# A change to a kernel

A Trainium2 kernel in raw Bass. Each change is traced through the code before it is run; then its result is given, and at the end why.

## The inputs

From the reference program:

~~~python
kernel_name = 'mk_sandwich_d2_jaxref_r8_e8e8c6'
~~~

The reference program's inputs, by name, type and shape:

~~~text
L0_attn_x: float32 [4, 512, 256]
L0_attn_W_in: float32 [1156, 256]
L0_attn_conv_w: float32 [640, 4]
L0_attn_conv_b: float32 [640]
L0_attn_A_log: float32 [4]
L0_attn_dt_bias: float32 [4]
L0_attn_D: float32 [4]
L0_attn_W_out: float32 [256, 512]
L0_ffn_W1: float32 [1024, 256]
L0_ffn_W2: float32 [256, 1024]
L0_ffn_W3: float32 [1024, 256]
L1_attn_memory: float32 [256, 128]
L1_attn_Wq: float32 [1024, 256]
L1_attn_Wk: float32 [1024, 128]
L1_attn_Wv: float32 [1024, 128]
L1_attn_Wo: float32 [256, 1024]
L1_attn_log_beta: float32 [8]
L1_attn_g_state: float32 [256]
L1_attn_b_state: float32 [256]
L1_attn_g_mem: float32 [128]
L1_attn_b_mem: float32 [128]
L1_ffn_ln1_w: float32 [256]
L1_ffn_ln2_w: float32 [256]
L1_ffn_kv_d_w: float32 [256, 64]
L1_ffn_q_d_w: float32 [256, 64]
L1_ffn_k_u_w: float32 [64, 128]
L1_ffn_v_u_w: float32 [64, 256]
L1_ffn_q_u_w: float32 [64, 128]
L1_ffn_rope_k_w: float32 [256, 128]
L1_ffn_rope_q_w: float32 [64, 128]
L1_ffn_o_w: float32 [256, 256]
L1_ffn_sh_gate: float32 [256, 128]
L1_ffn_sh_up: float32 [256, 128]
L1_ffn_sh_down: float32 [128, 256]
L1_ffn_r_gate: float32 [7, 256, 128]
L1_ffn_r_up: float32 [7, 256, 128]
L1_ffn_r_down: float32 [7, 128, 256]
L1_ffn_router_w: float32 [256, 7]
L1_ffn_router_b: float32 [7]
~~~

## The kernel

This version passes the check below. Parts that the changes do not touch are left out, as marked.

~~~python
from contextlib import ExitStack
import itertools
import numpy as np
import concourse.bass as bass
from concourse import mybir
F32 = mybir.dt.float32
BF16 = mybir.dt.bfloat16
ALU = mybir.AluOpType
ACT = mybir.ActivationFunctionType
AX = mybir.AxisListType
P = 128
B, S, D = 4, 512, 256
TPB = S // P
TILES = B * TPB
KD = D // P
# ... lines 16 to 21 left out
NHM, NMEM, MD = 8, 256, 128
KN = NMEM // P
STEPS = 3
# ... lines 25 to 40 left out
def norm_stats(dve, src, stats, mv):
    dve.bn_stats(stats, src)
    dve.drain()
    return dve.bn_aggr(mv, stats)
def load_block(nc, T):
    with nc.Block() as block:
        @block.gpsimd
        def _(pool):
# ... lines 49 to 51 left out
def layer0_block(nc, T, dram):
# ... lines 53 to 57 left out
    with ExitStack() as ctx:
# ... lines 59 to 63 left out
        bank = [ctx.enter_context(nc.psum_tensor(f"m_bank{i}", [P, 512], F32)) for i in range(8)]
# ... lines 65 to 111 left out
        ostats = sb("m_ostats", [P, 6])
        omv = sb("m_omv", [P, 2])
        ove = sb("m_ove", [P, 1])
        ors = sb("m_ors", [P, 1])
        onorm = sb("m_onorm", [P, D])
# ... lines 117 to 131 left out
        xnT_in_psum, xnT_ready = sem("m_xnT_in_psum"), sem("m_xnT_ready")
# ... lines 133 to 141 left out
        ms_ready, rms_ready, yz_ready, yzT_in_psum, yzT_ready, o_done, omv_ready, ors_ready, x_ready = (
            sem("m_" + n) for n in ("ms_ready", "rms_ready", "yz_ready", "yzT_in_psum", "yzT_ready", "o_done",
                                    "omv_ready", "ors_ready", "x_ready"))
# ... lines 145 to 149 left out
        f_o_done, f_omv_ready, f_ors_ready, f_x_ready = (sem("f_" + n) for n in (
            "o_done", "omv_ready", "ors_ready", "x_ready"))
# ... lines 152 to 162 left out
        def _(sp):
# ... lines 164 to 174 left out
        def _(dve):
# ... lines 176 to 184 left out
            def normed_rows(b):
# ... lines 186 to 188 left out
                for t in range(TPB):
                    last = dve.tensor_scalar(xn[:, t, :], X[:, b * TPB + t, :], mv[:, t, 0:1], rstd[:, t:t + 1],
                                             ALU.subtract, ALU.mult)
                last.then_inc(xn_ready, 1)
            def f_row_stats(f):
                dve.wait_ge(x_ready, at(f, TPB, TPB))
# ... lines 195 to 200 left out
            def f_normed_rows(f):
                dve.wait_ge(f_rstd_ready, f + 1)
                dve.wait_ge(xnT_in_psum, min(f + 2, B))
                for t in range(TPB):
                    last = dve.tensor_scalar(xn[:, t, :], X[:, f * TPB + t, :], f_mv[:, t, 0:1], f_rstd[:, t:t + 1],
                                             ALU.subtract, ALU.mult)
# ... lines 207 to 260 left out
            def f_stats_out(f, t):
# ... lines 262 to 264 left out
                norm_stats(dve, bank[t % 2][:, 0:D], f_ostats[:], f_omv[:, t, :]).then_inc(f_omv_ready, 1)
            def f_out(f, t):
# ... lines 267 to 269 left out
                dve.tensor_scalar(f_onorm[:], bank[t % 2][:, 0:D], f_omv[:, t, 0:1], f_ors[:, t:t + 1],
                                  ALU.subtract, ALU.mult)
                dve.drain()
                dve.tensor_tensor(X[:, f * TPB + t, :], X[:, f * TPB + t, :], f_onorm[:], ALU.add).then_inc(f_x_ready, 1)
            def chunk_sums(b, t):
# ... lines 275 to 285 left out
                dve.tensor_tensor(seg[:], cs, heads(cs_k[:]), ALU.subtract)
                dve.tensor_tensor(left[:], cs[:, :, P - 1], cs_k[:], ALU.subtract)
# ... lines 288 to 309 left out
            def chunk_stats(b, t):
                dve.wait_ge(o_done, at(b, TPB, t + 1))
                norm_stats(dve, bank[O][:, 0:D], ostats[:], omv[:]).then_inc(omv_ready, 1)
            def chunk_out(b, t):
                dve.wait_ge(ors_ready, at(b, TPB, t + 1))
                dve.tensor_scalar(onorm[:], bank[O][:, 0:D], omv[:, 0:1], ors[:, 0:1], ALU.subtract, ALU.mult)
                dve.drain()
                dve.tensor_tensor(X[:, b * TPB + t, :], X[:, b * TPB + t, :], onorm[:], ALU.add).then_inc(x_ready, 1)
# ... lines 318 to 380 left out
        def _(pool):
# ... lines 382 to 413 left out
            def out_rstd(b, t):
                pool.wait_ge(omv_ready, at(b, TPB, t + 1))
                pool.tensor_tensor(ove[:], omv[:, 1:2], T["eps"][:, 0:1], ALU.add)
                pool.drain()
                pool.tensor_tensor(ors[:], ove[:], T["half_neg"][:, 0:1], ALU.pow).then_inc(ors_ready, 1)
# ... lines 419 to 454 left out
            while span < HT:
# ... lines 456 to 458 left out
                last = pool.tensor_tensor(o[:, :, 1, :], a[:, :, 0, :], a[:, :, 1, :], ALU.subtract)
# ... lines 460 to 466 left out
        def _(act):
            act.wait_ge(T["s_small"], 16 * len(LOAD_SMALL))
            act.activation(neg_a[:], col("A_log"), ACT.Exp).then_inc(a_ready, 1)
            def columns(b):
# ... lines 471 to 473 left out
                last.then_inc(xnT_ready, 1)
# ... lines 475 to 530 left out
            def weights(b, j):
                if b:
                    return
                act.wait_ge(had_done, j + 1)
                act.activation(w2h[:, 2 * j:2 * j + 2, :], bank[j % 2][:], ACT.Copy,
                               scale=float(HID) ** -0.5).then_inc(w2h_ready, 1)
            def cycle(b):
# ... lines 538 to 567 left out
                weights(b, 0)
# ... lines 569 to 572 left out
                weights(b, 1)
                gate_square(b, 3)
                chunk_columns(b, 2)
                weights(b, 2)
                chunk_columns(b, 3)
                weights(b, 3)
# ... lines 579 to 584 left out
        def _(pe):
# ... lines 586 to 600 left out
            def project_steps(b):
                pe.wait_ge(xnT_ready, b + 1)
# ... lines 603 to 607 left out
            def project_conv(b, *js):
                for j in js:
# ... lines 610 to 613 left out
                    elif j >= 4:
# ... lines 615 to 645 left out
            def f_rows(f, t):
# ... lines 647 to 650 left out
                elif t >= 2:
                    pe.wait_ge(f_x_ready, at(f, TPB, t - 1))
                for j in range(HT):
                    last = pe.matmul(bank[t % 2][:, 0:D], hidden[j][:, t * P:(t + 1) * P], w2h[:, j, :],
                                     start=j == 0, stop=j == HT - 1)
                last.then_inc(f_o_done, 1)
            def weights(j):
                if j == 0:
                    pe.wait_ge(fly_ready, 1)
                elif j >= 2:
                    pe.wait_ge(w2h_ready, j - 1)
                pe.matmul(bank[j % 2][:], had[:], fly[:, 2 * j:2 * j + 2, :], start=True, stop=True).then_inc(had_done, 1)
            def chunk_front(b, t):
# ... lines 664 to 667 left out
                elif t == 3:
# ... lines 669 to 702 left out
            def chunk_columns(b, t):
# ... lines 704 to 706 left out
                elif t == 1:
# ... lines 708 to 713 left out
            def chunk_out(b, t):
                pe.wait_ge(yzT_ready, at(b, TPB, t + 1))
                if b or t:
                    pe.wait_ge(x_ready, at(b, TPB, t))
                for n in range(DI // P):
                    last = pe.matmul(bank[O][:, 0:D], yzT[:, n, :], w_out[:, n, :], start=n == 0,
                                     stop=n == DI // P - 1)
                last.then_inc(o_done, 1)
            def fill(b, t):
                if b == 0:
                    weights(t)
# ... lines 725 to 769 left out
def join_block(nc, T):
    X, ident, vec, w1, w3, fly, G1, G2, G3 = (T[n] for n in ("X", "ident", "vec", "w1", "w3", "fly", "G1", "G2", "G3"))
# ... lines 772 to 778 left out
    with ExitStack() as ctx:
# ... lines 780 to 783 left out
        bank = [ctx.enter_context(nc.psum_tensor(f"w_bank{i}", [P, 512], F32)) for i in range(8)]
# ... lines 785 to 802 left out
        gate_done, up_done, gate_ready, hidden_ready, o_done, omv_ready, ors_ready, x_ready = (
            sem("j_" + n) for n in ("gate_done", "up_done", "gate_ready", "hidden_ready", "o_done", "omv_ready", "ors_ready",
                                    "x_ready"))
        products = [(G, h) for h in range(NHM) for G in (G1, G2, G3)]
# ... lines 807 to 814 left out
        def _(dve):
# ... lines 816 to 822 left out
            def f_normed_rows():
                dve.wait_ge(f_rstd_ready, 1)
                for t in range(TPB):
                    last = dve.tensor_scalar(xn[:, t, :], X[:, first + t, :], f_mv[:, t, 0:1], f_rstd[:, t:t + 1],
                                             ALU.subtract, ALU.mult)
# ... lines 828 to 836 left out
            def memory_rows():
                dve.wait_ge(rstd_ready, 1)
                for r in range(KN):
                    last = dve.tensor_scalar(mn[:, r, :], memory[:, r, :], mv[:, r, 0:1], rstd[:, r:r + 1], ALU.subtract,
# ... lines 841 to 855 left out
            def f_stats_out(t):
                dve.wait_ge(o_done, t + 1)
                norm_stats(dve, bank[out_bank(t)][:, 0:D], f_ostats[:], f_omv[:, t, :]).then_inc(omv_ready, 1)
            def f_out(t):
                dve.wait_ge(ors_ready, t + 1)
                dve.tensor_scalar(f_onorm[:], bank[out_bank(t)][:, 0:D], f_omv[:, t, 0:1], f_ors[:, t:t + 1],
                                  ALU.subtract, ALU.mult)
                dve.drain()
                dve.tensor_tensor(X[:, first + t, :], X[:, first + t, :], f_onorm[:], ALU.add).then_inc(x_ready, 1)
# ... lines 865 to 885 left out
        def _(pool):
# ... lines 887 to 901 left out
        def _(act):
# ... lines 903 to 941 left out
        def _(pe):
# ... lines 943 to 964 left out
            def product(n):
# ... lines 966 to 969 left out
                elif n >= 4:
                    pe.wait_ge(dve_out if n % 2 else act_out, (n - 4) // 2 + 1)
                for piece in range(2):
                    lhs = (wq if G is G1 else VT)[:, h, piece * P:(piece + 1) * P]
                    rhs = wo[:, h, :] if G is G3 else KT[:, h, :]
                    last = pe.matmul(bank[g_bank(n)][:, piece * NMEM:(piece + 1) * NMEM], lhs, rhs, start=True, stop=True)
                last.then_inc(g_done, 1)
            def f_rows(t):
                if t == 0:
                    pe.wait_ge(hidden_ready, HT)
                for j in range(HT):
                    last = pe.matmul(bank[out_bank(t)][:, 0:D], hidden[j][:, t * P:(t + 1) * P], w2h[:, j, :],
# ... lines 982 to 997 left out
            keys_and_values(1)
            pair(2)
            keys_and_values(2)
            pair(3)
            keys_and_values(3)
            for j in range(4, HT):
                pair(j)
                product(2 * j - 8)
                product(2 * j - 7)
            for t in range(TPB):
                f_rows(t)
                product(8 + 2 * t)
                product(9 + 2 * t)
            for n in range(16, len(products)):
                product(n)
WARM = (1, 1, 1, 1)
DVE_HEADS = (0, 1, 2, 3, 4)
POOL_HEADS = (5, 6, 7)
DVE_CLIPS = ((), (), (), (3,))
FIRST_SLOT, LAST_SLOT = -4, TILES * STEPS - 1 + 8
NPAIR = NHM // 2
PASSES = 4
LANES = 4
UNITS = TILES * STEPS
TOP = 8
class Unit:
    def __init__(self, m):
        self.m, self.live = m, 0 <= m < UNITS
        self.lane, self.step = m % LANES, m // LANES % STEPS
        self.tile = m // (LANES * STEPS) * LANES + self.lane
        self.first, self.last = self.step == 0, self.step == STEPS - 1
def memory_block(nc, T, dram):
    X, ident, vec, G1, G2, G3 = (T[n] for n in ("X", "ident", "vec", "G1", "G2", "G3"))
    col = lambda name, k: vec[:, VEC[name][0] + k:VEC[name][0] + k + 1]
    with ExitStack() as ctx:
        def sb(name, shape, dt=F32):
            return ctx.enter_context(nc.sbuf_tensor(name, shape, dt))
        def sem(name):
            return ctx.enter_context(nc.semaphore("r_" + name))
        bank = ctx.enter_context(nc.psum_tensor("r_bank", [P, 8, 512], F32))
# ... lines 1038 to 1043 stand in the diff
        wT = sb("r_wT", [P, LANES, NHM, KN, P])
        top = sb("r_top", [P, LANES, NHM, TOP])
        PAD = TOP // 2
        fold = [sb(f"r_fold{i}", [P, LANES, 2 * NHM, PAD + TOP]) for i in range(3)]
        mean8 = sb("r_mean8", [P, LANES, NHM, TOP])
        room = sb("r_room", [P, LANES, NHM, TOP])
        back = sb("r_back", [P, LANES, NHM, TOP])
        neg8 = sb("r_neg8", [P, LANES, NHM])
        inv_k = sb("r_inv_k", [P, NHM, TOP])
        neg_inv_k = sb("r_neg_inv_k", [P, NHM, TOP])
        inv_n = sb("r_inv_n", [P, NHM])
        moments = sb("r_moments", [P, LANES, NHM, 3])
        spread = sb("r_spread", [P, LANES, NHM])
        meansq = sb("r_meansq", [P, LANES, NHM])
        s2 = sb("r_s2", [P, LANES, NHM])
        root = sb("r_root", [P, LANES, NHM])
        inv = sb("r_inv", [P, LANES, NHM])
        shift = sb("r_shift", [P, LANES, NHM])
        stats = sb("r_stats", [P, LANES, 6])
        mv = sb("r_mv", [P, LANES, 2])
        var2 = sb("r_var2", [P, LANES])
        rstd = sb("r_rstd", [P, LANES])
        xn = sb("r_xn", [P, 2, D])
        xnT = sb("r_xnT", [P, 2, KD, P])
        ostats = sb("r_ostats", [P, 6])
        omv = sb("r_omv", [P, 2])
        ove = sb("r_ove", [P, 1])
        ors = sb("r_ors", [P, 1])
        onorm = sb("r_onorm", [P, D])
        one_eps = sb("r_one_eps", [P, 1])
        eps_sq = sb("r_eps_sq", [P, 1])
        ready = sem("ready")
        stats_ready, rstd_ready, xn_ready, xnT_in_psum, xnT_ready = (sem(n) for n in (
            "stats_ready", "rstd_ready", "xn_ready", "xnT_in_psum", "xnT_ready"))
        scores_done, top_ready, centred, squared, sum2, sum4, sum8, mean_ready, msq_ready, gap_ready, room_ready = (
            sem(n) for n in ("scores_done", "top_ready", "centred", "squared", "sum2", "sum4", "sum8", "mean_ready",
                             "msq_ready", "gap_ready", "room_ready"))
        clear_ready, troot_ready, back_ready, bound_ready, start_ready = (sem(n) for n in (
            "clear_ready", "troot_ready", "back_ready", "bound_ready", "start_ready"))
        clipped, dve_clipped, moments_ready, inv_ready, s2_ready, root_ready, shift_ready = (
            [sem(f"{n}{k}") for k in range(PASSES)] for n in (
                "clipped", "dve_clipped", "moments_ready", "inv_ready", "s2_ready", "root_ready", "shift_ready"))
        dve_weights, pool_weights, wT_in_psum, wT_ready = (sem(n) for n in (
# ... lines 1087 to 1092 stand in the diff
            return a.tile * per + n
        def of_unit(a, per=1, n=1):
            return a.m * per + n
        @block.sync
        def _(sp):
            for name in LOAD_MOE:
                sp.dma_start(T[name][:], dram[name]).then_inc(T["s_moe"], 16)
            for name in LOAD_EXP:
                sp.dma_start(T[name][:], dram[name]).then_inc(T["s_exp"], 16)
        @block.vector
        def _(dve):
            def tile_stats(a):
                if not (a.live and a.first):
                    return
                dve.bn_stats(stats[:, a.lane, :], X[:, a.tile, :])
                dve.drain()
                dve.bn_aggr(mv[:, a.lane, :], stats[:, a.lane, :]).then_inc(stats_ready, 1)
            def tile_rows(a):
                if not (a.live and a.first):
                    return
                dve.wait_ge(rstd_ready, of_tile(a))
                if a.tile >= 2:
                    dve.wait_ge(xnT_in_psum, a.tile - 1)
                dve.tensor_scalar(xn[:, a.tile % 2, :], X[:, a.tile, :], mv[:, a.lane, 0:1], rstd[:, a.lane:a.lane + 1],
                                  ALU.subtract, ALU.mult).then_inc(xn_ready, 1)
            def largest(a, *heads):
                if not a.live:
                    return
                for h in heads:
                    if h % 2 == 0:
                        dve.wait_ge(scores_done, of_unit(a, NPAIR, h // 2 + 1))
                    last = dve.max(top[:, a.lane, h, :], scores[:, h, :])
                    if h == NHM - 1:
                        last.then_inc(top_ready, 1)
            def clear(a):
                if not a.live:
                    return
                dve.wait_ge(room_ready, of_unit(a))
                dve.tensor_scalar(room[:, a.lane], room[:, a.lane], 0.0, None, ALU.max).then_inc(clear_ready, 1)
            def bound(a):
                if not a.live:
                    return
                dve.wait_ge(back_ready, of_unit(a))
                dve.tensor_tensor(back[:, a.lane], back[:, a.lane], fold[0][:, a.lane, 0:NHM, PAD:], ALU.min)
                dve.drain()
                dve.tensor_reduce(neg8[:, a.lane], back[:, a.lane], AX.X, ALU.max, negate=True).then_inc(bound_ready, 1)
            def clip(a, k, *heads):
                if not a.live:
                    return
                dve.wait_ge(shift_ready[k - 1], of_unit(a))
                for h in heads:
                    last = dve.tensor_scalar(u[a.lane][:, h, :], u[a.lane][:, h, :], shift[:, a.lane, h:h + 1], 0.0,
                                             ALU.add, ALU.max)
                    if h % 2:
                        last.then_inc(dve_clipped[k], 1)
            def take_moments(a, k, *pairs):
                if not a.live:
                    return
                for p in pairs:
                    if p in DVE_CLIPS[k]:
                        dve.wait_ge(dve_clipped[k], of_unit(a, len(DVE_CLIPS[k]), DVE_CLIPS[k].index(p) + 1))
                    else:
                        dve.wait_ge(clipped[k], of_unit(a, NPAIR - len(DVE_CLIPS[k]), p + 1 - sum(q < p for q in DVE_CLIPS[k])))
                    last = dve.bn_stats(moments[:, a.lane, 2 * p:2 * p + 2, :].rearrange("p two c -> p (two c)"),
                                        u[a.lane][:, 2 * p:2 * p + 2, :].rearrange("p two n -> p n two"))
                    if p == NPAIR - 1:
                        last.then_inc(moments_ready[k], 1)
            def invert(a, k):
                if not a.live:
                    return
                dve.wait_ge(moments_ready[k], of_unit(a))
                dve.reciprocal(inv[:, a.lane], means(a)).then_inc(inv_ready[k], 1)
            def weights(a, *heads):
                if not a.live:
                    return
                dve.wait_ge(shift_ready[PASSES - 1], of_unit(a))
                for h in heads:
                    dve.tensor_scalar(u[a.lane][:, h, :], u[a.lane][:, h, :], shift[:, a.lane, h:h + 1], 0.0, ALU.add,
                                      ALU.max).then_inc(dve_weights, 1)
            def out_stats(a):
# ... lines 1173 to 1184 stand in the diff
                dve.drain()
                for t in range(TPB):
                    dve.bn_stats(T["e_stats"][:, t, :], X[:, t, :])
                dve.drain()
                for t in range(TPB):
                    last = dve.bn_aggr(T["e_mv"][:, t, :], T["e_stats"][:, t, :])
                last.then_inc(T["s_e_stats"], 1)
            def first_batch_rows():
                dve.wait_ge(T["s_e_rms"], 1)
                for t in range(TPB):
                    last = dve.tensor_scalar(T["e_xr"][:, t, :], X[:, t, :], T["e_mv"][:, t, 0:1],
                                             T["e_rms"][:, t:t + 1], ALU.subtract, ALU.mult)
                last.then_inc(T["s_e_xr"], 1)
            for n in range(FIRST_SLOT, LAST_SLOT + 1):
                if n == LAST_SLOT - 3:
                    first_batch_stats()
                if n == LAST_SLOT - 1:
                    first_batch_rows()
                largest(Unit(n - 4), 6, 7)
                take_moments(Unit(n - 5), 1, 0)
                invert(Unit(n - 6), 2)
                take_moments(Unit(n - 5), 1, 1, 2)
                weights(Unit(n - 7), 1, 2)
                tile_rows(Unit(n - 2))
                take_moments(Unit(n - 5), 1, 3)
                invert(Unit(n - 5), 1)
                weights(Unit(n - 7), 3)
                take_moments(Unit(n - 6), 3, 0)
# ... lines 1213 to 1218 stand in the diff
                clip(Unit(n - 6), 3, 7)
                take_moments(Unit(n - 6), 3, 2, 3)
                out_stats(Unit(n - 8))
                take_moments(Unit(n - 4), 0, 0)
                invert(Unit(n - 6), 3)
                take_moments(Unit(n - 4), 0, 1)
                take_moments(Unit(n - 5), 2, 0)
                out_norm(Unit(n - 8))
                take_moments(Unit(n - 4), 0, 2)
                largest(Unit(n - 3), 0, 1)
                take_moments(Unit(n - 4), 0, 3)
                weights(Unit(n - 6), 0)
                largest(Unit(n - 3), 2, 3)
                take_moments(Unit(n - 5), 2, 1)
                invert(Unit(n - 4), 0)
                take_moments(Unit(n - 5), 2, 2)
                largest(Unit(n - 3), 4)
                take_moments(Unit(n - 5), 2, 3)
                largest(Unit(n - 3), 5)
        @block.gpsimd
        def _(pool):
            pool.memset(one_eps[:], 1.0 + EPS)
            pool.memset(eps_sq[:], EPS * EPS)
            pool.memset(inv_n[:], 1.0 / NMEM)
            for k in range(TOP):
                pool.memset(inv_k[:, :, k:k + 1], 1.0 / (k + 1))
                pool.memset(neg_inv_k[:, :, k:k + 1], -1.0 / (k + 1))
            for f in fold:
                pool.memset(f[:, :, :, 0:PAD], 0.0)
            pool.drain()
            def tile_rstd(a):
                if not (a.live and a.first):
                    return
                v = var2[:, a.lane:a.lane + 1]
                pool.wait_ge(stats_ready, of_tile(a))
                pool.tensor_tensor(v, mv[:, a.lane, 1:2], one_eps[:], ALU.mult)
                pool.drain()
                pool.tensor_tensor(v, v, eps_sq[:], ALU.add)
                pool.drain()
                pool.tensor_tensor(rstd[:, a.lane:a.lane + 1], v, T["half_neg"][:, 0:1], ALU.pow).then_inc(rstd_ready, 1)
            def centre(a):
                if not a.live:
                    return
                pool.wait_ge(top_ready, of_unit(a))
                pool.tensor_tensor(fold[0][:, a.lane, 0:NHM, PAD:], top[:, a.lane],
                                   top[:, a.lane, :, 0:1].to_broadcast([P, NHM, TOP]), ALU.subtract).then_inc(centred, 1)
            def square(a):
# ... lines 1266 to 1268 left out
                pool.wait_ge(centred, of_unit(a))
                pool.tensor_tensor(fold[0][:, a.lane, NHM:, PAD:], y, y, ALU.mult).then_inc(squared, 1)
            def running_sum(a, i):
# ... lines 1272 to 1276 left out
                pool.wait_ge(done, of_unit(a))
                pool.tensor_tensor(to[:, a.lane, :, PAD:], src[:, a.lane, :, PAD:],
                                   src[:, a.lane, :, PAD - back_by:PAD + TOP - back_by], ALU.add).then_inc(made, 1)
            def mean_and_gap(a):
                if not a.live:
                    return
                pool.wait_ge(sum8, of_unit(a))
# ... lines 1284 to 1286 left out
            def mean_square(a):
                if not a.live:
                    return
                pool.wait_ge(mean_ready, of_unit(a))
                pool.tensor_tensor(back[:, a.lane], mean8[:, a.lane], mean8[:, a.lane], ALU.mult).then_inc(msq_ready, 1)
            def add_gap(a):
                if not a.live:
                    return
                pool.wait_ge(msq_ready, of_unit(a))
                pool.tensor_tensor(room[:, a.lane], room[:, a.lane], back[:, a.lane], ALU.add).then_inc(gap_ready, 1)
            def add_room(a):
                if not a.live:
                    return
                pool.wait_ge(gap_ready, of_unit(a))
                pool.tensor_tensor(room[:, a.lane], room[:, a.lane], inv_k[:], ALU.add).then_inc(room_ready, 1)
            def step_back(a):
                if not a.live:
                    return
                pool.wait_ge(troot_ready, of_unit(a))
                pool.tensor_tensor(back[:, a.lane], mean8[:, a.lane], room[:, a.lane], ALU.subtract).then_inc(back_ready, 1)
            def start(a):
                if not a.live:
                    return
                pool.wait_ge(bound_ready, of_unit(a))
                pool.tensor_tensor(shift[:, a.lane], neg8[:, a.lane], top[:, a.lane, :, 0], ALU.subtract).then_inc(start_ready, 1)
            def second_moment(a, k):
                if not a.live:
                    return
                pool.wait_ge(moments_ready[k], of_unit(a))
# ... lines 1316 to 1319 left out
            def newton(a, k):
                if not a.live:
                    return
                pool.wait_ge(root_ready[k], of_unit(a))
                pool.tensor_tensor(spread[:, a.lane], root[:, a.lane], s2[:, a.lane], ALU.subtract)
                pool.wait_ge(inv_ready[k], of_unit(a))
                pool.drain()
                pool.tensor_tensor(shift[:, a.lane], spread[:, a.lane], inv[:, a.lane], ALU.mult).then_inc(shift_ready[k], 1)
            def weights(a, *heads):
                if not a.live:
                    return
                pool.wait_ge(shift_ready[PASSES - 1], of_unit(a))
                for h in heads:
                    pool.tensor_scalar(u[a.lane][:, h, :], u[a.lane][:, h, :], shift[:, a.lane, h:h + 1], 0.0, ALU.add,
                                       ALU.max).then_inc(pool_weights, 1)
            def out_rstd(a):
                if not (a.live and a.last):
                    return
                pool.wait_ge(ostats_ready, of_tile(a))
                pool.tensor_tensor(ove[:], omv[:, 1:2], T["eps"][:, 0:1], ALU.add)
                pool.drain()
                pool.tensor_tensor(ors[:], ove[:], T["half_neg"][:, 0:1], ALU.pow).then_inc(ors_ready, 1)
            def first_batch_norms():
                var, rstd, rms, mv = (T["e_" + n] for n in ("var", "rstd", "rms", "mv"))
                eps, half_neg = T["eps"][:, 0:TPB], T["half_neg"][:, 0:TPB]
                pool.wait_ge(T["s_e_stats"], 1)
                pool.tensor_tensor(var[:], mv[:, :, 1], eps, ALU.add)
                pool.drain()
                pool.tensor_tensor(rstd[:], var[:], half_neg, ALU.pow)
                pool.drain()
                pool.tensor_tensor(var[:], rstd[:], rstd[:], ALU.mult)
                pool.drain()
                pool.tensor_tensor(var[:], var[:], mv[:, :, 1], ALU.mult)
                pool.drain()
                pool.tensor_tensor(var[:], var[:], eps, ALU.add)
                pool.drain()
                pool.tensor_tensor(rms[:], var[:], half_neg, ALU.pow)
                pool.drain()
                pool.tensor_tensor(rms[:], rms[:], rstd[:], ALU.mult).then_inc(T["s_e_rms"], 1)
            for n in range(FIRST_SLOT, LAST_SLOT + 1):
                if n == LAST_SLOT - 3:
                    first_batch_norms()
                add_room(Unit(n - 3))
                second_moment(Unit(n - 4), 1)
                step_back(Unit(n - 3))
                newton(Unit(n - 4), 1)
                start(Unit(n - 3))
                second_moment(Unit(n - 5), 3)
# ... lines 1368 to 1378 stand in the diff
                running_sum(Unit(n - 2), 0)
                running_sum(Unit(n - 2), 1)
                newton(Unit(n - 4), 2)
                running_sum(Unit(n - 2), 2)
                mean_and_gap(Unit(n - 2))
                mean_square(Unit(n - 2))
                add_gap(Unit(n - 2))
        @block.scalar
        def _(act):
            def tile_columns(a):
                if not (a.live and a.first):
                    return
                act.wait_ge(xnT_in_psum, of_tile(a))
                if a.tile >= 2:
                    before = Unit(a.m - 2 if a.tile % LANES >= 2 else a.m - 2 - LANES * (STEPS - 1))
                    act.wait_ge(scores_done, of_unit(before, NPAIR, NPAIR))
                for i in range(KD):
                    last = act.activation(xnT[:, a.tile % 2, i, :], bank[:, ROWS, i * P:(i + 1) * P], ACT.Identity,
                                          scale=col("g_state", i), bias=col("b_state", i))
                last.then_inc(xnT_ready, 1)
            def bound_root(a):
                if not a.live:
                    return
                act.wait_ge(clear_ready, of_unit(a))
                act.activation(room[:, a.lane], room[:, a.lane], ACT.Sqrt).then_inc(troot_ready, 1)
            def clip(a, k, *heads):
                if not a.live:
                    return
                if k:
                    act.wait_ge(shift_ready[k - 1], of_unit(a))
                else:
                    act.wait_ge(start_ready, of_unit(a))
                for h in heads:
                    last = act.activation(u[a.lane][:, h, :], u[a.lane][:, h, :] if k else scores[:, h, :], ACT.Relu,
                                          bias=shift[:, a.lane, h:h + 1])
                    if h % 2:
                        last.then_inc(clipped[k], 1)
            def newton_root(a, k):
                if not a.live:
                    return
                act.wait_ge(s2_ready[k], of_unit(a))
                act.activation(root[:, a.lane], s2[:, a.lane], ACT.Sqrt, scale=1.0 / NMEM).then_inc(root_ready[k], 1)
            def columns(a, *pairs):
                if not a.live:
                    return
                if a.first and a.tile >= LANES and 0 in pairs:
                    act.wait_ge(out_done, of_tile(a) - LANES)
                for p in pairs:
                    act.wait_ge(wT_in_psum, of_unit(a, NPAIR, p + 1))
                    act.activation(wT[:, a.lane, 2 * p:2 * p + 2, :, :], bank[:, TB + p % 2, :], ACT.Square).then_inc(wT_ready, 1)
# ... lines 1429 to 1440 left out
                clip(Unit(n + 1), 1, 4, 5, 6, 7)
                tile_columns(Unit(n + 3))
                clip(Unit(n - 0), 3, 0, 1, 2)
                columns(Unit(n - 1), 0)
                clip(Unit(n - 0), 3, 3, 4)
                bound_root(Unit(n + 2))
                clip(Unit(n - 0), 3, 5)
                newton_root(Unit(n + 1), 1)
                columns(Unit(n - 1), 1)
                clip(Unit(n + 1), 2, 0)
        @block.tensor
        def _(pe):
            def tile_transpose(a):
                if not (a.live and a.first):
                    return
                pe.wait_ge(xn_ready, of_tile(a))
                if a.tile:
                    pe.wait_ge(xnT_ready, a.tile)
                for i in range(KD):
                    last = pe.transpose(bank[:, ROWS, i * P:(i + 1) * P], xn[:, a.tile % 2, i * P:(i + 1) * P], ident[:])
                last.then_inc(xnT_in_psum, 1)
            def score(a, *pairs):
                if not a.live:
                    return
                for p in pairs:
                    if a.first:
                        pe.wait_ge(xnT_ready, of_tile(a))
                    else:
                        pe.wait_ge(wT_ready, of_unit(Unit(a.m - LANES), NPAIR, p + 1))
                    if a.m:
                        pe.wait_ge(clipped[0], of_unit(Unit(a.m - 1), NPAIR, p + 1))
                    for h in (2 * p, 2 * p + 1):
                        for i in range(2):
                            lhs = xnT[:, a.tile % 2, i, :] if a.first else wT[:, a.lane, h, i, :]
                            last = pe.matmul(scores[:, h, :], lhs, (G1 if a.first else G2)[:, h, i, :], start=i == 0, stop=i == 1)
                    last.then_inc(scores_done, 1)
            def transpose(a, *pairs):
                if not a.live:
                    return
# ... lines 1480 to 1491 stand in the diff
                                            ident[:])
                    last.then_inc(wT_in_psum, 1)
            def output(a, *pairs):
                if not (a.live and a.last):
# ... lines 1496 to 1506 stand in the diff
            for n in range(FIRST_SLOT, LAST_SLOT + 1):
                score(Unit(n + 2), 0, 1, 2, 3)
                output(Unit(n - 2), 0, 1)
                transpose(Unit(n - 1), 0)
                output(Unit(n - 2), 2)
                tile_transpose(Unit(n + 4))
                transpose(Unit(n - 1), 1)
                output(Unit(n - 2), 3)
                transpose(Unit(n - 1), 2, 3)
def experts_block(nc, T, out):
    X, ident, vec = T["X"], T["ident"], T["vec"]
    kvq_d, k_pe, q_pe, rk_pe, halves = (T[n] for n in ("kvq_d", "k_pe", "q_pe", "rk_pe", "halves"))
    cos_t, sin_t, v_u, o_w = (T[n] for n in ("cos_t", "sin_t", "v_u", "o_w"))
    router, before = T["router"], T["before"]
    gate, up, down = T["gate"], T["up"], T["down"]
    col = lambda name, k: vec[:, VEC[name][0] + k:VEC[name][0] + k + 1]
    HA = HDA + 1
    SLOT = 32
    LOOKS = [[(3, 0)], [(2, 0), (0, 3 * P)], [(1, 0)]]
    NL = 4 * len(LOOKS)
    TURNS = [(3, 0), (3, 1), (3, 2), (3, 3), (2, 0), (2, 1), (2, 2), (0, 0), (1, 0), (1, 1)]
    NT = len(TURNS)
    TURNED = (4, 8, 10)
    SEEN = (4, 4, 4, 4, 8, 8, 8, 8, 12, 12)
    P_AT = [4 * P + 3 * P, 8 * P, 4 * P, 0]
    P_COLS = 10 * P
    PARTS = [("k", 0), ("q", 0), ("k", 1), ("q", 1)]
    NP = len(PARTS)
    HALF = HDA // 4
    SWAP = [r if r % HDA < HDA // 2 else r + HALF if r % HDA < HDA // 2 + HALF else r - HALF for r in range(SLOT)]
    t_users, t_use = [], {}
    def t_take(a, g, r, name, count):
        t_use[a, g, r] = len(t_users)
        t_users.append((name, count))
    def t_turns(a, g, *rs):
        for r in rs:
            t_take(a, g, r, "copied", (a * NG + g) * NT + r + 1)
    def t_values(a, g):
        t_take(a, g, "values", "ot", a * NG + g + 1)
# ... lines 1546 to 1559 left out
    with ExitStack() as ctx:
# ... lines 1561 to 1565 left out
        bank = [banks[:, i, :] for i in range(8)]
        LOOK, TURN, GATE, UP = 0, 4, 6, 7
        stats, mv, rstd, var, rms, xr = (T["e_" + n] for n in ("stats", "mv", "rstd", "var", "rms", "xr"))
        ostats = sb("e_ostats", [P, TPB, 6])
        omv = sb("e_omv", [P, TPB, 2])
        orstd = sb("e_orstd", [P, TPB])
        x0 = sb("e_x0", [P, TPB, D])
        h_rows = [sb(f"e_h_rows{i}", [P, TPB, D]) for i in range(2)]
# ... lines 1574 to 1597 left out
        AO = sb("e_AO", [P, TPB, D])
        AOT = sb("e_AOT", [P, KD, S])
        act_gate = sb("e_act_gate", [P, 2, S])
        squares = act_gate[:].rearrange("p a (t d) -> p (a t) d", d=D)
# ... lines 1602 to 1612 left out
        names = ("zeros", "stats", "rms", "xr", "xT_in_psum", "xT", "lat_done", "lat", "a_done", "parts", "rot", "kq", "qt",
                 "v_done", "v", "look", "take", "exp", "tr", "copied", "pv_done", "ot", "o_rows", "ao", "aot_in_psum", "aot",
                 "proj_done", "h", "ms", "r3", "hn", "hT_in_psum", "hT", "logits_done", "logits", "expl", "gate_done",
                 "up_done", "act_gate", "gated", "hidden", "down_done", "acc", "ostats", "orstd", "x_out")
# ... lines 1617 to 1633 left out
        def _(dve):
# ... lines 1635 to 1642 left out
            def rms_rows(b):
# ... lines 1644 to 1648 left out
                for t in range(TPB):
                    last = dve.tensor_scalar(xr[:, t, :], X[:, b * TPB + t, :], mv[:, t, 0:1], rms[:, t:t + 1],
                                             ALU.subtract, ALU.mult)
                last.then_inc(R["xr"], 1)
            def normed_rows(b):
                for t in range(TPB):
                    dve.tensor_scalar(x0[:, t, :], X[:, b * TPB + t, :], mv[:, t, 0:1], rstd[:, t:t + 1], ALU.subtract,
# ... lines 1656 to 1728 left out
            def combine(b, e, half):
                dve.wait_ge(R["down_done"], at(b, NEXP * 2, e * 2 + half + 1))
                for t in (2 * half, 2 * half + 1):
                    share = 1.0 / 16.0 if e == 0 else w[:, t, e - 1:e]
                    last = dve.scalar_tensor_tensor(h_rows[b % 2][:, t, :], bank[down_bank(b, half)][:, t % 2 * D:(t % 2 + 1) * D],
                                                    share, h_rows[b % 2][:, t, :], ALU.mult, ALU.add)
                last.then_inc(R["acc"], 1)
            def out_stats(b):
                dve.wait_ge(R["acc"], at(b, NEXP * 2, NEXP * 2))
                for t in range(TPB):
                    dve.bn_stats(ostats[:, t, :], h_rows[b % 2][:, t, :])
                dve.drain()
                for t in range(TPB):
                    last = dve.bn_aggr(omv[:, t, :], ostats[:, t, :])
                last.then_inc(R["ostats"], 1)
            def out_rows(b):
                dve.wait_ge(R["orstd"], b + 1)
                rows_b = h_rows[b % 2]
                for t in range(TPB):
                    dve.tensor_scalar(rows_b[:, t, :], rows_b[:, t, :], omv[:, t, 0:1], orstd[:, t:t + 1], ALU.subtract,
                                      ALU.mult)
                dve.drain()
                for t in range(TPB):
                    last = dve.tensor_tensor(X[:, b * TPB + t, :], X[:, b * TPB + t, :], rows_b[:, t, :], ALU.add)
                last.then_inc(R["x_out"], 1)
            def middle(b):
                more = b + 1 < B
                if b >= 0:
                    for t in range(TPB):
                        if t % 2 == 0:
                            dve.wait_ge(R["proj_done"], at(b, 2, t // 2 + 1))
                        dve.tensor_tensor(h_rows[b % 2][:, t, :], x0[:, t, :], bank[2 + t // 2][:, t % 2 * D:(t % 2 + 1) * D],
# ... lines 1761 to 1774 left out
            def overlap(b):
                a, work = b + 1, b >= 0
                for g in range(NG):
# ... lines 1778 to 1801 left out
                    if work and b and g == 2:
                        out_rows(b - 1)
# ... lines 1804 to 1815 left out
            def experts(b):
                for e in range(NEXP):
# ... lines 1818 to 1825 left out
                    if e == 1:
                        out_rows(b - 1)
# ... lines 1828 to 1835 left out
            out_rows(B - 1)
        @block.sync
        def _(sp):
# ... lines 1839 to 1843 left out
        def _(pool):
# ... lines 1845 to 1874 left out
            def out_norm(b):
                pool.wait_ge(R["ostats"], b + 1)
                pool.tensor_tensor(var[:], omv[:, :, 1], eps, ALU.add)
# ... lines 1878 to 1896 left out
        def _(act):
# ... lines 1898 to 1905 left out
            def values(b):
                if b == 0:
                    act.wait_ge(R["zeros"], 1)
                for n in range(2):
                    act.wait_ge(R["v_done"], at(b, 2, n + 1))
                    for t in range(2):
                        last = act.activation(V[:, 2 * n + t, :, 0:HDA],
                                              bank[4 + n][:, t * D:(t + 1) * D].rearrange("p (h c) -> p h c", c=HDA),
                                              ACT.Copy)
                    last.then_inc(R["v"], 1)
            def attended(b):
                for n in range(2):
                    act.wait_ge(R["aot_in_psum"], at(b, 2, n + 1))
                    for t in (2 * n, 2 * n + 1):
                        last = act.activation(AOT[:, :, t * P:(t + 1) * P],
                                              bank[n][:, t % 2 * D:(t % 2 + 1) * D].rearrange("p (k q) -> p k q", k=KD),
                                              ACT.Copy)
                    last.then_inc(R["aot"], 1)
            def mean_squares(b):
                for t in range(TPB):
                    act.wait_ge(R["h"], at(b, TPB, t + 1))
                    act.activation(squares[:, t, :], h_rows[b % 2][:, t, :], ACT.Square, scale=float(D) ** -0.5,
# ... lines 1928 to 2033 left out
        def _(pe):
            pe.wait_ge(T["s_moe"], 16 * len(LOAD_MOE))
            pe.wait_ge(T["s_exp"], 16 * len(LOAD_EXP))
            def keep_clock(o, count):
                for _ in range(count):
# ... lines 2039 to 2055 left out
            def values(b):
                pe.wait_ge(R["lat"], b + 1)
                for n in range(2):
                    for t in (2 * n, 2 * n + 1):
                        last = pe.matmul(bank[4 + n][:, t % 2 * D:(t % 2 + 1) * D], lat[:, t * P:(t + 1) * P], v_u[:],
                                         start=True, stop=True)
                    last.then_inc(R["v_done"], 1)
            def keys_or_queries(b, n):
# ... lines 2064 to 2068 left out
                elif n == 0 and b >= 2:
# ... lines 2070 to 2085 left out
            def project(b):
                for n in range(2):
                    pe.wait_ge(R["aot"], at(b, 2, n + 1))
                    for t in (2 * n, 2 * n + 1):
                        for k in range(KD):
                            last = pe.matmul(bank[2 + n][:, t % 2 * D:(t % 2 + 1) * D], AOT[:, k, t * P:(t + 1) * P],
# ... lines 2092 to 2166 left out
            def gate_half(b, e, k):
                if k == 0 and b + 1 < B and e >= 2:
                    pe.wait_ge(R["acc"], at(b, NEXP * 2, 2 * (e - 2) + 1))
                elif k == 0 and b + 1 < B and e:
                    pe.wait_ge(R["gated"], at(b, NEXP, 1))
                elif k == 0 and e >= 2:
# ... lines 2173 to 2176 left out
            def up_half(b, e, k):
                if k == 0 and b + 1 < B and e >= 2:
                    pe.wait_ge(R["acc"], at(b, NEXP * 2, 2 * (e - 2) + 2))
                elif k == 0 and b + 1 < B and e:
                    pe.wait_ge(R["hidden"], at(b, NEXP, 1))
                elif k == 0 and e >= 2:
# ... lines 2183 to 2186 left out
            def down_half(b, e, half):
# ... lines 2188 to 2191 left out
                elif b + 1 < B:
                    pe.wait_ge(R["hidden" if half else "gated"], at(b, NEXP, e + 2))
                for t in (2 * half, 2 * half + 1):
                    last = pe.matmul(bank[down_bank(b, half)][:, t % 2 * D:(t % 2 + 1) * D],
                                     hidden[:, e % 2, t * P:(t + 1) * P], down[:, e, :], start=True, stop=True)
                last.then_inc(R["down_done"], 1)
            def piece(b, g, k):
# ... lines 2199 to 2201 left out
                elif k < 2:
                    gate_half(b, e0, k)
                elif k < 4:
                    up_half(b, e0, k - 2)
                elif k < 6:
                    if g:
                        down_half(b, e0 - 1, k - 4)
                elif k < 8:
                    gate_half(b, e1, k - 6)
                elif k < 10:
# ... lines 2212 to 2214 left out
            def overlap(b):
                a, work = b + 1, b >= 0
                for g in range(NG):
# ... lines 2218 to 2222 left out
                    piece(b, g, 0)
                    if g:
                        turn(a, g - 1, 8)
                    piece(b, g, 1)
                    if g:
                        turn(a, g - 1, 9)
                    piece(b, g, 2)
                    if g:
                        weigh(a, g - 1)
                    piece(b, g, 3)
                    look(a, g, 1)
                    piece(b, g, 4)
                    turn(a, g, 0, 1)
                    piece(b, g, 5)
                    turn(a, g, 2)
                    piece(b, g, 6)
                    turn(a, g, 3)
                    piece(b, g, 7)
# ... lines 2241 to 2243 left out
                    piece(b, g, 8)
                    turn(a, g, 4, 5)
                    piece(b, g, 9)
                    turn(a, g, 6)
                    piece(b, g, 10)
# ... lines 2249 to 2281 left out
def program(nc, dram, shapes, out, upto=4):
# ... lines 2283 to 2286 left out
    with ExitStack() as keep:
        for name in ("s_x", "s_xs", "s_small", "s_ssm", "s_ffn", "s_mem", "s_moe", "s_exp", "s_out"):
            T[name] = keep.enter_context(nc.semaphore(name))
        T["X"] = keep.enter_context(nc.sbuf_tensor("X", [P, TILES, D], F32))
# ... lines 2291 to 2296 left out
        T["mem_arena"] = keep.enter_context(nc.sbuf_tensor("mem_arena", [P, sum(widths)], F32))
# ... lines 2298 to 2302 left out
        with ExitStack() as layer0:
            place(layer0, LOAD_FFN)
            T["fly"] = layer0.enter_context(nc.sbuf_tensor("fly", [P, HT, D], F32))
            for name, shape in (("m_xn", (TPB, D)), ("f_stats", (TPB, 6)), ("f_mv", (TPB, 2)), ("f_var_eps", (TPB,)),
                                ("f_rstd", (TPB,)), ("f_xnT", (KD, S)), ("f_act_gate", (2, S)),
                                ("f_hidden", (HT // 2, S)), ("f_ostats", (6,)), ("f_omv", (TPB, 2)), ("f_ove", (TPB,)),
                                ("f_ors", (TPB,)), ("f_onorm", (D,))):
# ... lines 2310 to 2318 left out
        for name, shape in (("e_stats", (TPB, 6)), ("e_mv", (TPB, 2)), ("e_rstd", (TPB,)), ("e_var", (TPB,)),
                            ("e_rms", (TPB,)), ("e_xr", (TPB, D))):
# ... lines 2321 to 2327 left out
        with nc.Block() as block:
            @block.sync
            def _(sp):
# ... lines 2331 to 2363 left out
    before = np.zeros((P, NR, NEXP), f)
# ... lines 2365 to 2370 left out
def lay_out(i):
# ... lines 2372 to 2374 left out
    out["x"] = np.ascontiguousarray(g("L0_attn_x").reshape(TILES, P, D).transpose(1, 0, 2))
# ... lines 2376 to 2429 left out
def kernel(**inputs):
# ... lines 2431 to 2439 left out
    out = nc.dram_tensor("out_x", (B, S, D), F32, kind="ExternalOutput").ap()
# ... lines 2441 to 2443 left out
~~~

## The check

Each version is built for the chip and then run in the instruction-level simulator with its race detector on. The run must end, and the outputs must be finite and agree with the reference within bounds. A version can fail by a data race, a semaphore race, a deadlock, NaN or inf, wrong values, a read of memory that it has not written, or a refusal by the build. The simulator fills memory that was never written with NaN and refuses most reads of bytes that still belong to an earlier tile. The race detector takes semaphore waits and drains, with what follows from them, as order. Queue order serves between TensorE's matmuls and transposes, except in the row-tile case below; on another engine it does not order a compute instruction's write after an earlier compute instruction's read, whatever the distance. It also counts as data races, when nothing orders them, two engines on one PSUM bank and 32-partition quadrant, reads included; two matmuls from different row tiles of one tiling mode into one bank and quadrant; and two Pool instructions in which different Q7 cores both read or both write the same 16 partitions, the cores being counted from each operand's start partition. A wait on an engine's compute instruction covers its earlier compute instructions. Most reads of SBUF or PSUM bytes last written under another tensor's name are refused, padding included.

## Change 1, to the kernel above

~~~diff
--- before.py
+++ after.py
@@ -1038,6 +1038,7 @@
         SC, TB, ROWS, OUT = 0, 4, 6, 7
         scores = bank[:, SC:SC + NPAIR, :].rearrange("p b (two n) -> p (b two) n", two=2)
         spare = T["mem_arena"]
+        ending = TILES - LANES
         big = NHM * NMEM
         u = [spare[:, l * big:(l + 1) * big].rearrange("p (h n) -> p h n", h=NHM) for l in range(LANES - 1)]
         u.append(sb("r_u", [P, NHM, NMEM])[:])
@@ -1087,6 +1088,12 @@
             "dve_weights", "pool_weights", "wT_in_psum", "wT_ready"))
         out_done, ostats_ready, ors_ready, x_ready = (sem(n) for n in ("out_done", "ostats_ready", "ors_ready", "x_ready"))
         block = ctx.enter_context(nc.Block())
+        def out_rows(a):
+            return bank[:, ROWS if a.tile > ending and a.tile % 2 else OUT, 0:D]
+        def dve_heads(a):
+            return tuple(range(NHM)) if a.m == UNITS - 1 else DVE_HEADS
+        def pool_heads(a):
+            return () if a.m == UNITS - 1 else POOL_HEADS
         def means(a):
             return moments[:, a.lane, :, 1]
         def of_tile(a, per=1, n=1):
@@ -1173,12 +1180,12 @@
                 if not (a.live and a.last):
                     return
                 dve.wait_ge(out_done, of_tile(a))
-                norm_stats(dve, bank[:, OUT, 0:D], ostats[:], omv[:]).then_inc(ostats_ready, 1)
+                norm_stats(dve, out_rows(a), ostats[:], omv[:]).then_inc(ostats_ready, 1)
             def out_norm(a):
                 if not (a.live and a.last):
                     return
                 dve.wait_ge(ors_ready, of_tile(a))
-                dve.tensor_scalar(onorm[:], bank[:, OUT, 0:D], omv[:, 0:1], ors[:, 0:1], ALU.subtract, ALU.mult)
+                dve.tensor_scalar(onorm[:], out_rows(a), omv[:, 0:1], ors[:, 0:1], ALU.subtract, ALU.mult)
                 dve.drain()
                 dve.tensor_tensor(X[:, a.tile, :], X[:, a.tile, :], onorm[:], ALU.add).then_inc(x_ready, 1)
             def first_batch_stats():
@@ -1213,6 +1220,8 @@
                 tile_stats(Unit(n + 4))
                 clear(Unit(n - 4))
                 weights(Unit(n - 7), 4)
+                if n - 7 == UNITS - 1:
+                    weights(Unit(n - 7), 5, 6, 7)
                 clip(Unit(n - 6), 3, 6)
                 take_moments(Unit(n - 6), 3, 1)
                 bound(Unit(n - 4))
@@ -1368,11 +1377,14 @@
                 tile_rstd(Unit(n + 3))
                 out_rstd(Unit(n - 7))
                 newton(Unit(n - 5), 3)
-                weights(Unit(n - 5), 5)
+                if n - 5 != UNITS - 1:
+                    weights(Unit(n - 5), 5)
                 second_moment(Unit(n - 3), 0)
-                weights(Unit(n - 5), 6)
+                if n - 5 != UNITS - 1:
+                    weights(Unit(n - 5), 6)
                 newton(Unit(n - 3), 0)
-                weights(Unit(n - 5), 7)
+                if n - 5 != UNITS - 1:
+                    weights(Unit(n - 5), 7)
                 second_moment(Unit(n - 4), 2)
                 centre(Unit(n - 2))
                 square(Unit(n - 2))
@@ -1480,12 +1492,12 @@
                 for p in pairs:
                     if a.m * NPAIR + p >= 2:
                         pe.wait_ge(wT_ready, of_unit(a, NPAIR, p - 1))
-                    for _ in range(WARM[p]):
+                    for _ in range(0 if a.m and Unit(a.m - 1).last else WARM[p]):
                         pe.matmul(bank[:, TB + p % 2, 0:NMEM], ident[:], G1[:, 0, 0, :], start=True, stop=True)
-                    if any(h // 2 == p for h in DVE_HEADS):
-                        pe.wait_ge(dve_weights, of_unit(a, len(DVE_HEADS), sum(h <= 2 * p + 1 for h in DVE_HEADS)))
-                    if any(h // 2 == p for h in POOL_HEADS):
-                        pe.wait_ge(pool_weights, of_unit(a, len(POOL_HEADS), sum(h <= 2 * p + 1 for h in POOL_HEADS)))
+                    if any(h // 2 == p for h in dve_heads(a)):
+                        pe.wait_ge(dve_weights, of_unit(a, len(DVE_HEADS), sum(h <= 2 * p + 1 for h in dve_heads(a))))
+                    if any(h // 2 == p for h in pool_heads(a)):
+                        pe.wait_ge(pool_weights, of_unit(a, len(POOL_HEADS), sum(h <= 2 * p + 1 for h in pool_heads(a))))
                     for i in range(4):
                         h, piece = 2 * p + i // KN, i % KN
                         last = pe.transpose(bank[:, TB + p % 2, i * P:(i + 1) * P], u[a.lane][:, h, piece * P:(piece + 1) * P],
@@ -1496,11 +1508,15 @@
                     return
                 for p in pairs:
                     pe.wait_ge(wT_ready, of_unit(a, NPAIR, p + 1))
-                    if p == 0 and a.tile:
+                    if p == 0 and a.tile == ending + 1:
+                        pe.wait_ge(xnT_ready, TILES)
+                    elif p == 0 and a.tile > ending:
+                        pe.wait_ge(x_ready, a.tile - 1)
+                    elif p == 0 and a.tile:
                         pe.wait_ge(x_ready, a.tile)
                     for i in range(4):
                         h, piece = 2 * p + i // KN, i % KN
-                        last = pe.matmul(bank[:, OUT, 0:D], wT[:, a.lane, h, piece, :], G3[:, h, piece, :],
+                        last = pe.matmul(out_rows(a), wT[:, a.lane, h, piece, :], G3[:, h, piece, :],
                                          start=h == 0 and piece == 0, stop=h == NHM - 1 and piece == KN - 1)
                     if p == NPAIR - 1:
                         last.then_inc(out_done, 1)
~~~

### Trace

1. Hunks in order.
   - `ending = TILES - LANES` is 16 - 4 = 12.
   - New helpers `out_rows`, `dve_heads` and `pool_heads` choose PSUM bank 6 (`ROWS`) or 7 (`OUT`), and the head lists for the last unit, m = 47.
   - `out_stats` and `out_norm` on DVE read `out_rows(a)`.
   - The DVE loop adds `weights(Unit(n - 7), 5, 6, 7)` when n - 7 is 47. It touches u lane 3, `shift` and `dve_weights`.
   - The Pool loop skips its weights for unit 47, and so the `pool_weights` increments with them.
   - `transpose` on PE drops the warm matmul where the previous unit is a last one, and waits through the new head lists.
   - `output` on PE writes `out_rows(a)` and waits on `xnT_ready` or on `x_ready` one lower for tiles 13 to 15.

2. Units and banks. UNITS is 48 and `tile = m // 12 * 4 + m % 4`. The last-step units 44, 45, 46 and 47 carry tiles 12, 13, 14 and 15. `a.tile > ending and a.tile % 2` sends tiles 13 and 15 to bank 6, while 12 and 14 stay on bank 7. All tiles up to 11 stay on bank 7. PE, `bn_stats` and `tensor_scalar` call the same helper with the same unit, so writer and readers agree. A [P, 256] fp32 slice fills half of one bank, and VectorE may read PSUM. `ROWS` and `OUT` are defined before the helpers run.

3. Is bank 6 free when tile 13 is written? Its other users are `tile_transpose` on PE and `tile_columns` on ACT. The last transpose is tile 15, unit 39, at PE slot n = 35, while `output` for unit 45 is at n = 47, so PE queue order covers the write. The ACT reads end with `last.then_inc(xnT_ready, 1)`, once per tile and 16 in all. `pe.wait_ge(xnT_ready, TILES)` asks for 16, so every ACT read of bank 6 has ended. No later first-step unit is live.

4. Is each bank free at reuse? Tile 12 takes the last branch and waits `x_ready` 12, meaning tiles 0 to 11 are done with bank 7. Tile 14 waits `x_ready` 13, so tile 12's DVE reads of bank 7 are over. Tile 15 waits 14, so tile 13's reads of bank 6 are over. The increment is on the add after `tensor_scalar`, and covers that earlier PSUM read. While DVE reads tile 12 in bank 7, PE may write tile 13 in bank 6. The Trainium skill's PSUM page makes a collision a matter of the same bank and quadrant, so these do not meet. The first matmul of each group has `start` true, and clears only its own bank's bits.

5. What did the lost `x_ready` wait order besides the bank? `ostats`, `omv`, `ove`, `ors` and `onorm` are single buffers, and before this change PE serialised tile 13 behind tile 12's finish. Each needs checking on its own, since DVE queue order does not place a write after an earlier read.
   - DVE runs `out_stats(Unit(n - 8))` and then `out_norm(Unit(n - 8))` within a slot: tile 12 at n = 52, tile 13 at n = 53.
   - `ostats`: tile 13's `bn_stats` writes it after tile 12's `bn_aggr` read it. The `dve.drain()` inside tile 12's `out_norm` lies between.
   - `omv`: tile 13's `bn_aggr` writes it after tile 12's `tensor_scalar` read. The same drain, and the one in `norm_stats`, separate them. Pool's read for tile 12 ended before `ors_ready` 13, which DVE waited for in `out_norm` of tile 12.
   - `onorm`: tile 13's `tensor_scalar` overwrites what tile 12's add read. The drain in tile 13's `norm_stats` comes between them.

6. Pool's side of those buffers. `out_rstd` of tile 13 waits `ostats_ready` 14, made by tile 13's `bn_aggr`, which stands behind tile 12's `out_norm` on DVE. That wait therefore covers DVE's read of `ors`. It also covers Pool's own read of `ove`: DVE had waited for `ors_ready` 13, the increment of that very pow. The chain repeats for 14 and 15 without needing PE.

7. Counts of `dve_weights`. Units 0 to 46 give 5 each, or 235. Unit 47 gives head 0 at n = 53, heads 1 and 2, 3 and 4 at n = 54, then 5, 6 and 7 directly after 4, for n = 54 lies inside the range ending at 55. The total is 243. PE asks 47 * 5 + 2, 4, 6, 8 = 237, 239, 241 and 243, met in exactly that head order. Unit 46's head 4 is issued at n = 53 before unit 47's head 0, so the counts stay unmixed. `len(DVE_HEADS)` staying 5 as the multiplier is right because only the final unit is longer. For unit 47 `pool_heads` is empty, so no wait on `pool_weights` is issued. For a middle unit such as 20, pair 2 waits 105 on DVE and 61 on Pool, as before.

8. Are heads 5 to 7 safe for DVE to overwrite? `weights` waits `shift_ready[3]` at 48. Pool's newton makes it after `moments_ready[3]`, which sits on the last `bn_stats` of unit 47 (pair 3). That covers DVE's reads and its clips of heads 6 and 7. ACT's clip of head 5 was waited for through `clipped[3]` before pair 2's moments. The [P, 1] `shift` operand and the in-place form match heads 0 to 4. Pool at n = 52 skips all three heads, so no head is processed twice, and no later live unit rewrites lane 3.

9. Can a cycle form at the tail?
   - PE at n = 48 runs `output` of unit 46 pairs 0 and 1, then `transpose` of 47 pair 0, `output` pair 2, `transpose` pair 1, `output` pair 3, then `transpose` pairs 2 and 3.
   - `output` of 46 needs `x_ready` 13, from DVE at n = 52. Transposes 0 and 1 need heads 0 to 3, issued at n = 53 and early in n = 54.
   - The DVE wait for `out_done` 15 comes at n = 54, after heads 1 to 7, and PE can reach it.
   - Pool at n = 52 waits `ostats_ready` 14 before making unit 47's `shift_ready[3]`. DVE issues `out_stats` of 45 at n = 53 ahead of `weights(Unit(n - 6), 0)`, and needs `out_done` 14, for which PE needs unit 46's heads 0 to 3, all earlier on DVE. No ring closes.

10. Does the dropped warm matmul carry an order or a value? It is skipped for units 9 to 12, 21 to 24, 33 to 36 and 45 to 47. The wait on `wT_ready` ahead of it stays, so ACT's read of bank 4 or 5 is still ordered before the transposes. The four transposes cover all 512 columns, so nothing of the warm result is read. m = 0 is guarded by `a.m and`.

11. Weighing. No count disagrees, no bank is shared unordered, and the single buffers remain separated by drains and by the `ors_ready` and `ostats_ready` chain. The riskiest new access is tile 13's output in bank 6 together with the `omv` and `onorm` reuse no longer held by PE. `pe.wait_ge(xnT_ready, TILES)` closes the first, and the drains in `norm_stats` and `out_norm` close the second. The forecast is a pass.

Verdict before the run: it passes the check (chance of passing: 93 in 100).

### Result

The version passed the check. It also gave the right result on a Trainium2 chip.

## Why change 1 passed

A near version failed with a data race:

~~~text
PsumBankConflict: PSUM bank conflict (core 0): PE WRITE(r_bank) and the earlier DVE READ(r_bank) both use PSUM bank 7, partitions 0-31, and nothing orders them: the earlier instruction is DVE instruction #1095 and engine PE is only synchronized with DVE instructions through #1088.
[cut]
~~~

From that version to this one:

~~~diff
--- before.py
+++ after.py
@@ -1039,5 +1039,5 @@
         scores = bank[:, SC:SC + NPAIR, :].rearrange("p b (two n) -> p (b two) n", two=2)
         spare = T["mem_arena"]
-        outs = [bank[:, OUT, i * D:(i + 1) * D] for i in range(2)]
+        ending = TILES - LANES
         big = NHM * NMEM
         u = [spare[:, l * big:(l + 1) * big].rearrange("p (h n) -> p h n", h=NHM) for l in range(LANES - 1)]
@@ -1089,4 +1089,6 @@
         out_done, ostats_ready, ors_ready, x_ready = (sem(n) for n in ("out_done", "ostats_ready", "ors_ready", "x_ready"))
         block = ctx.enter_context(nc.Block())
+        def out_rows(a):
+            return bank[:, ROWS if a.tile > ending and a.tile % 2 else OUT, 0:D]
         def dve_heads(a):
             return tuple(range(NHM)) if a.m == UNITS - 1 else DVE_HEADS
@@ -1179,10 +1181,10 @@
                     return
                 dve.wait_ge(out_done, of_tile(a))
-                norm_stats(dve, outs[a.tile % 2], ostats[:], omv[:]).then_inc(ostats_ready, 1)
+                norm_stats(dve, out_rows(a), ostats[:], omv[:]).then_inc(ostats_ready, 1)
             def out_norm(a):
                 if not (a.live and a.last):
                     return
                 dve.wait_ge(ors_ready, of_tile(a))
-                dve.tensor_scalar(onorm[:], outs[a.tile % 2], omv[:, 0:1], ors[:, 0:1], ALU.subtract, ALU.mult)
+                dve.tensor_scalar(onorm[:], out_rows(a), omv[:, 0:1], ors[:, 0:1], ALU.subtract, ALU.mult)
                 dve.drain()
                 dve.tensor_tensor(X[:, a.tile, :], X[:, a.tile, :], onorm[:], ALU.add).then_inc(x_ready, 1)
@@ -1507,9 +1509,13 @@
                 for p in pairs:
                     pe.wait_ge(wT_ready, of_unit(a, NPAIR, p + 1))
-                    if p == 0 and a.tile >= 2:
+                    if p == 0 and a.tile == ending + 1:
+                        pe.wait_ge(xnT_ready, TILES)
+                    elif p == 0 and a.tile > ending:
                         pe.wait_ge(x_ready, a.tile - 1)
+                    elif p == 0 and a.tile:
+                        pe.wait_ge(x_ready, a.tile)
                     for i in range(4):
                         h, piece = 2 * p + i // KN, i % KN
-                        last = pe.matmul(outs[a.tile % 2], wT[:, a.lane, h, piece, :], G3[:, h, piece, :],
+                        last = pe.matmul(out_rows(a), wT[:, a.lane, h, piece, :], G3[:, h, piece, :],
                                          start=h == 0 and piece == 0, stop=h == NHM - 1 and piece == KN - 1)
                     if p == NPAIR - 1:
~~~

The easiest place to break is letting PE start a tile's output while DVE still reads the previous tile. In the near version, `outs` gave alternate tiles two column halves, `i * D:(i + 1) * D`, of one bank, `OUT` = 7. PE waited only `x_ready` at `a.tile - 1`, which covers the tile two back.

The message shows a PE write and a DVE read in bank 7, partitions 0-31, with PE synchronized only through #1088 and the read being #1095. Likely #1095 is a read of the previous tile's half; the message does not name the tile. The deciding rule, in the message and the PSUM page, is bank and quadrant: disjoint columns do not help.

Here `out_rows` puts tiles 13 and 15 on bank 6 and leaves every other tile on 7. From tile 1 to tile 12, PE waits `x_ready` at `a.tile`, so the previous tile is finished. Tile 13 waits `xnT_ready` at `TILES` (16), which ends ACT's last reads of bank 6. Tiles 14 and 15 wait `x_ready` 13 and 14, so the tile two back has left the same bank, while the neighbour tile sits in the other.

`omv`, `onorm` and `ors` stay single, kept apart by DVE drains and the `ostats_ready` and `ors_ready` waits.

The trace in hindsight. The forecast was right. Steps 3 and 4 decided it: bank 6 is free after 16 `xnT_ready` increments, and tiles 14 and 15 reuse a bank only after the tile two back has left it. The recount agrees: units 44 to 47 carry tiles 12 to 15; `dve_weights` reaches 235 + 8 = 243; PE asks 237, 239, 241, 243; unit 20 pair 2 asks 105 and 61. The passing run settles the tail cycle doubt of step 9 and the single buffers of steps 5 and 6 in the simulator. The reported correct chip result is separate evidence. Step 9 rested in part on left-out lines: the printed ACT loop has no `columns` call for pairs 2 and 3, so those calls must stand in lines 1429 to 1440, and `output` waits for their `wT_ready` increments.

To carry over. When a change lets TensorE write the next output while VectorE reads the previous one, place the two in different banks rather than column halves of one, and check the wait before each bank's reuse against that bank's last reader, including its earlier users on other engines.
